# A change to a kernel

A Trainium2 kernel in raw Bass for eight cores. Each change is traced through the code before it is run; then its result is given, and at the end why.

## The inputs

From the reference program:

~~~python
kernel_name = 'mk_prb_d1_jaxref_2048_58958e'
def setup_inputs(seed: int = 0):
    np.random.seed(seed)
    _w = jnp.asarray
    def _L0_attn_setup():
        import jax, jax.numpy as jnp
        import numpy as np
        H = 64
        P = 64
        HID = 2048
        N = 128
        G_ = 1
        LC = 256
        K = 4
        INTER = 2 * HID
        CONV_DIM = INTER + 2 * G_ * N
        PROJ = INTER + CONV_DIM + H
        EPS = 1e-05
        def segment_sum(x):
            T = x.shape[-1]
            xe = jnp.broadcast_to(x[..., None], x.shape + (T,))
            mask_lo = jnp.tril(jnp.ones((T, T), dtype=bool), -1)
            xe = jnp.where(mask_lo, xe, 0.0)
            seg = jnp.cumsum(xe, axis=-2)
            mask = jnp.tril(jnp.ones((T, T), dtype=bool), 0)
            return jnp.where(mask, seg, -jnp.inf)
        key = jax.random.key(seed)
        ks = jax.random.split(key, 4)
        B, S = (4, 1024)
        return {'hidden_states': jax.random.normal(ks[0], (B, S, HID), jnp.float32), 'in_proj_w': jax.random.normal(ks[1], (HID, PROJ), jnp.float32) * 0.02, 'in_proj_b': jnp.zeros((PROJ,), jnp.float32), 'conv_w': jax.random.normal(ks[2], (CONV_DIM, K), jnp.float32) * 0.2, 'dt_bias': jnp.ones((H,), jnp.float32), 'A_log': jnp.log(jnp.arange(1, H + 1, dtype=jnp.float32)), 'D': jnp.ones((H,), jnp.float32), 'norm_weight': jnp.ones((INTER,), jnp.float32), 'out_proj_w': jax.random.normal(ks[3], (INTER, HID), jnp.float32) * 0.02, 'out_proj_b': jnp.zeros((HID,), jnp.float32)}
    _L0_attn_in = _L0_attn_setup()
    def _L0_ffn_setup():
        import jax, jax.numpy as jnp
        import numpy as np
        E, TOPK, H, I = (8, 2, 2048, 4096)
        SOFTCAP = 30.0
        key = jax.random.key(seed)
        ks = jax.random.split(key, 5)
        s = 1.0 / np.sqrt(H)
        si = 1.0 / np.sqrt(I)
        return {'hidden_states': jax.random.normal(ks[0], (4, 2048, H), jnp.float32), 'w_gate': jax.random.normal(ks[1], (H, E), jnp.float32) * s, 'w1': jax.random.normal(ks[2], (E, H, I), jnp.float32) * s, 'w3': jax.random.normal(ks[3], (E, H, I), jnp.float32) * s, 'w2': jax.random.normal(ks[4], (E, I, H), jnp.float32) * si}
    _L0_ffn_in = _L0_ffn_setup()
    _d = {
        "L0_attn_hidden_states": _L0_attn_in["hidden_states"],
        "L0_attn_in_proj_w": _L0_attn_in["in_proj_w"],
        "L0_attn_in_proj_b": _L0_attn_in["in_proj_b"],
        "L0_attn_conv_w": _L0_attn_in["conv_w"],
        "L0_attn_dt_bias": _L0_attn_in["dt_bias"],
        "L0_attn_A_log": _L0_attn_in["A_log"],
        "L0_attn_D": _L0_attn_in["D"],
        "L0_attn_norm_weight": _L0_attn_in["norm_weight"],
        "L0_attn_out_proj_w": _L0_attn_in["out_proj_w"],
        "L0_attn_out_proj_b": _L0_attn_in["out_proj_b"],
        "L0_ffn_w_gate": _L0_ffn_in["w_gate"],
        "L0_ffn_w1": _L0_ffn_in["w1"],
        "L0_ffn_w3": _L0_ffn_in["w3"],
        "L0_ffn_w2": _L0_ffn_in["w2"],
    }
    _x0 = _d["L0_attn_hidden_states"]
    _d["L0_attn_hidden_states"] = jax.random.normal(jax.random.fold_in(jax.random.key(seed), 1), (4, 2048, 2048), dtype=_x0.dtype)
    del _x0
    return _d
~~~

## The kernel

This version passes the check below. Parts that the changes do not touch are left out, as marked.

~~~python
import numpy as np
from collections import namedtuple
from contextlib import ExitStack
import concourse.bacc as bacc
import concourse.bass as bass
import concourse.mybir as mybir
from concourse.bass_utils import run_bass_kernel_spmd
F32 = mybir.dt.float32
BF16 = mybir.dt.bfloat16
I32 = mybir.dt.int32
ALU = mybir.AluOpType
AF = mybir.ActivationFunctionType
AX = mybir.AxisListType
D = 2048
TPC = 1024
H = 64
KCV = 4
INTER = 4096
CONV = 4352
NCT = 34
NK = 16
NFT = 32
EPS = 1e-5
NBT = [8, 8, 6, 4, 4, 3, 3, 2]
NSP = 3
HBT = [4, 4, 3]
NTILE = sum(NBT)
ORDER = [3, 4, 5, 6, 0, 1, 2, 7]
NSMALL = 4
EW = [128 * (HBT[r] if r < NSP else NBT[r]) for r in range(8)]
NPS = [2 if r < NSP else 1 for r in range(8)]
RING = 6
def before(r, count):
    return sum(count[q] for q in ORDER[:ORDER.index(r)])
def small(r):
    return ORDER.index(r) < NSMALL
TB0 = [before(r, NBT) for r in range(8)]
Job = namedtuple("Job", "kind main ft u0 nu q s")
XI = 24
def projection_jobs():
    jobs, u, q, s = [], 0, 0, 0
    def add(kind, main, ft, nu, conv, staged):
        nonlocal u, q, s
        jobs.append(Job(kind, main, ft, u, nu, q if conv else None, s if staged else None))
        u, q, s = u + nu, q + int(conv), s + int(staged)
# ... lines 46 to 48 left out
    for ft in range(NFT):
# ... lines 50 to 54 left out
    for ft in range(NFT):
        add("hs", 1, ft, 2, True, True)
    for ft in range(NFT):
        add("gate", 1, ft, 2, False, True)
    return jobs
JOBS = projection_jobs()
JH = [3 + ft if ft < XI else 6 + ft for ft in range(NFT)]
JDT, JB, JC = XI + 3, XI + 4, XI + 5
CONVS = [job for job in JOBS if job.q is not None]
WR = 6
N2, NPRE = 38, 42
SLOT_OF = {n: (n - NPRE + 1) * 176 // (len(JOBS) - NPRE) - 1 for n in range(NPRE, len(JOBS))}
JOB_AT = {slot: n for n, slot in SLOT_OF.items()}
class Own:
    def __init__(self, eng, sem):
        self.eng, self.sem, self.n = eng, sem, 0
    def mark(self, inst):
        inst.then_inc(self.sem, 1)
        self.n += 1
    def settle(self):
        self.eng.wait_ge(self.sem, self.n)
    def step(self, inst):
        self.mark(inst)
        self.settle()
def build_nc():
    nc = bacc.Bacc("TRN2", target_bir_lowering=False)
    es = ExitStack()
    def din(name, shape):
        return nc.dram_tensor(name, list(shape), F32, kind="ExternalInput").ap()
    def dint(name, shape, dtype):
        return nc.dram_tensor(name, list(shape), dtype, kind="Internal").ap()
# ... lines 86 to 112 left out
    o_out = nc.dram_tensor("o_out", [TPC, D], F32, kind="ExternalOutput").ap()
# ... lines 114 to 118 left out
    sg_d = dint("sg_d", (NFT, 128, TPC), BF16)
    tab_d = dint("tab_d", (NTILE * 128, 4), F32)
    w1_rows = w1_t.rearrange("e t p c -> (e t p) c")
    w3_rows = w3_t.rearrange("e t p c -> (e t p) c")
    w2_rows = w2_t.rearrange("e t h p c -> (e t h p) c")
    def sbt(name, shape, dtype=F32):
        return es.enter_context(nc.sbuf_tensor(name, list(shape), dtype)).ap()
    def sem(name):
        return es.enter_context(nc.semaphore(name))
    def sems(name, n):
        return [sem(f"{name}{i}") for i in range(n)]
    id128b = sbt("id128b", (128, 128), BF16)
    id128fs = sbt("id128fs", (128, 128))
    id64fs = sbt("id64fs", (64, 64))
    onesf = sbt("onesf", (64, 128))
    trib = sbt("trib", (128, 128), BF16)
    onesb = sbt("onesb", (128, 128), BF16)
    selb = sbt("selb", (128, 32), BF16)
    maskb = sbt("maskb", (128, 128), BF16)
    rtc = sbt("rtc", (128, 112))
    convw = sbt("convw", (128, NCT * KCV))
    prev3 = sbt("prev3", (128, NCT * 3))
    sb_ba = sbt("sb_ba", (128, NCT))
    w3ba = sbt("w3ba", (128, NCT))
    sb_bg = sbt("sb_bg", (128, NFT))
    sb_dexp = sbt("sb_dexp", (128, 32))
    sb_nw = sbt("sb_nw", (128, 32))
    sb_hm = sbt("sb_hm", (128, 1))
    sb_wg = sbt("sb_wg", (128, NK * 8), BF16)
    sb_badt = sbt("sb_badt", (64, 1))
    sb_dtb = sbt("sb_dtb", (64, 1))
    aneg = sbt("aneg", (64, 1))
    epsc = sbt("epsc", (128, 1))
    bnst = sbt("bnst", (128, 2 * 24))
    lnst = sbt("lnst", (128, 2 * 4))
    rstd = sbt("rstd", (128, 8))
    decv = sbt("decv", (64, 8))
    bah = sbt("bah", (128, 1))
    rec = sbt("rec", (128, 16, 4))
    sidx = sbt("sidx", (128, 16), I32)
    cntI = sbt("cntI", (128, 16), I32)
    slotT = sbt("slotT", (128, NTILE, 4))
    tokI = sbt("tokI", (128, NTILE), I32)
    destI = sbt("destI", (128, 4 * NTILE), I32)
    gateS = sbt("gateS", (128, NTILE))
    widx = sbt("widx", (128, 256), I32)
    MEM = 50688
    mem = es.enter_context(nc.sbuf_tensor("mem", [128, MEM], F32))
    def sf(o, n, parts=128):
        return mem.ap()[0:parts, o:o + n]
    def sb(o, n, parts=128):
        return mem.ap().bitcast(BF16)[0:parts, 2 * o:2 * o + n]
    x0 = [sb(k * 512, TPC) for k in range(NK)]
    x1 = [sb(8192 + k * 512, TPC) for k in range(NK)]
    Kept = namedtuple("Kept", "ebT wT decB apart bT cm gt s0")
    def kept(o):
        return Kept(sf(o, 512), sf(o + 512, 512), sf(o + 1024, 512),
                    [sb(o + 1536 + i * 512, TPC) for i in range(2)], sb(o + 2560, TPC),
                    sb(o + 3072, TPC), sf(o + 3584, 1024), sf(o + 4608, INTER))
    ebT, wT, decB, apart, bT, cm, gt, s0 = kept(16384)
    kept_p, kept_s = sf(16384, 8704), sf(15872, 8704)
    sk = kept(15872)
    ln_x = [sf(26112 + i * D, D) for i in range(3)]
# ... lines 182 to 192 left out
    def w_buf(n):
        return wring[n % WR] if n < N2 else wring[(n - N2) % 2]
    bch = sb(41992, TPC)
    dtp, dtv, acum, wex, tmpd = (sf(42504 + i * 1024, 1024, 64) for i in range(5))
    tmp2 = sf(47624, 1024, 64)
    a16 = [sb(48648 + i * 512, TPC, 64) for i in range(3)]
    yT_large = [sf(24576 + i * 1024, 1024) for i in range(2)]
    yT_small = [sf(20480 + i * 512, 512) for i in range(2)]
    xgs = [sb(26624 + i * 1024, 2048) for i in range(3)]
    rows_large = [sf(29696 + i * 4096, 4096) for i in range(2)]
    rows_small = [sf(21504 + i * 2048, 2048) for i in range(2)]
    s1_large = [sb(37888 + i * 256, 512) for i in range(2)]
    s1_small = [sb(25600 + i * 256, 512) for i in range(2)]
    ring = [sb(38400 + i * 2048, 4096) for i in range(RING)]
    def xg_half(r, b):
        w = EW[r] * NPS[r]
        return sb((8192 if small(r) else 0) + b * 4 * w, 8 * w)
    def xg(r, k):
        w = EW[r] * NPS[r]
        return sb((8192 if small(r) else 0) + k * w // 2, w)
    def h_tile(r, it):
        w = EW[r] * NPS[r]
        return sb((12288 if small(r) else 8192) + it * w // 2, w)
    def yTb(r, b):
        return (yT_small if small(r) else yT_large)[b]
    def rowsb(r, b):
        return (rows_small if small(r) else rows_large)[b]
    def s1b(r, b):
        return (s1_small if small(r) else s1_large)[b]
    eb = [[sf((i * 2 + j) * 512, 512) for j in range(2)] for i in range(2)]
    hsg = [sb(2048, 4096), sb(12288, 4096)]
    sgg = [sb(4096, 4096), sb(6144, 4096)]
    sbf = [[sb(o + c * 256, 512) for c in range(8)] for o in (8192, 29696)]
    hsw = [sb(10240 + i * 256, 512) for i in range(4)]
    sst = [sf(11264 + i * 512, 512) for i in range(2)]
    stmp = sf(14336, 512)
    eax = [sf(14848 + i * 512, 512) for i in range(2)]
    hsT = [sb(24576 + i * 2048, 4096) for i in range(2)]
    mt = [sb(28672 + i * 256, 512) for i in range(2)]
    sq = [sb(29184 + i * 256, 512) for i in range(2)]
    y1 = [sf(31744 + i * 512, 512) for i in range(2)]
    yt = [sf(32768 + i * 512, 512) for i in range(2)]
    xgr = [sb(34304 + ft * 512, TPC) for ft in range(NFT)]
    woc = [sb(i * 8192, 16384) for i in range(2)]
    xr = [sf(16384 + i * 512, 512) for i in range(2)]
    ya = [sf(17408 + i * 512, 512) for i in range(2)]
    yb = [sf(18432 + i * 512, 512) for i in range(2)]
    ob = [sf(19456 + i * 512, 512) for i in range(2)]
    bo_s = sf(20480, D)
    psb = [es.enter_context(nc.psum_tensor(f"psb{i}", [128, 512], F32)) for i in range(8)]
    def psf(i, n=512, p=128):
        return psb[i].ap()[0:p, 0:n]
    def psh(i, n=1024, p=128):
        return psb[i].ap().bitcast(BF16)[0:p, 0:n]
    cs_ld, cg_ld, cs_ms, aneg_ex, cs_dv, tb_in = (sem(n) for n in (
# ... lines 248 to 252 left out
        "rt_mm", "rt_th", "rt_mx", "rt_ex", "rt_mask", "rt_cnt", "rt_rec"))
    tb_sc, tb_ld, tb_idx = (sem(n) for n in ("tb_sc", "tb_ld", "tb_idx"))
    wr_ld, wr2_ld, st_sp = sems("wr_ld", WR), sems("wr2_ld", 2), sems("st_sp", 3)
    dt_mm, dt_ln, dt_rdy, pj_mm, pj_ev, cv_rdy, bc_rdy, st_rdy = (sem(n) for n in (
        "dt_mm", "dt_ln", "dt_rdy", "pj_mm", "pj_ev", "cv_rdy", "bc_rdy", "st_rdy"))
    sc_ac, sc_df, sc_ex, sc_w, tm_tr, tm_ev, bt_tr, bt_ev, ht_tr, tw_ev, u0_mm, s0_ev = (
        sem(n) for n in ("sc_ac", "sc_df", "sc_ex", "sc_w", "tm_tr", "tm_ev", "bt_tr", "bt_ev",
                         "ht_tr", "tw_ev", "u0_mm", "s0_ev"))
    ap_rdy, ap_ld, g_mm, g_ev, dc_mm, dc_ev = (sem(n) for n in (
        "ap_rdy", "ap_ld", "g_mm", "g_ev", "dc_mm", "dc_ev"))
    sv_st, sv_ld = sem("sv_st"), sem("sv_ld")
    hg_ld, sg_ld = sems("hg_ld", 2), sems("sg_ld", 2)
    sa_mm, er_act, ea_act, mt_rdy, yd_mm, yo_mm, y1_rdy, yt_rdy, ys_rdy, xg_rdy = (
        sem(n) for n in ("sa_mm", "er_act", "ea_act", "mt_rdy", "yd_mm", "yo_mm", "y1_rdy",
                         "yt_rdy", "ys_rdy", "xg_rdy"))
    hx_tr, hx_ev, hw_rdy, us_mm, dk_rdy, ss_rdy, sb_rdy, sq_rdy, ss_mm = (sem(n) for n in (
        "hx_tr", "hx_ev", "hw_rdy", "us_mm", "dk_rdy", "ss_rdy", "sb_rdy", "sq_rdy", "ss_mm"))
    rs_act, rs_rdy, op_mm, op_ev, bo_ld = (sem(n) for n in (
        "rs_act", "rs_rdy", "op_mm", "op_ev", "bo_ld"))
    wo_ld, xr_ld, o_st = sems("wo_ld", 4), sems("xr_ld", 2), sems("o_st", 2)
    xz_rdy = sem("xz_rdy")
    fw_ld, xg_ld, sc_st = sems("fw_ld", RING), sems("xg_ld", 3), sems("sc_st", 2)
    ti_tr, ti_ev6, ti_ev7, fa_mm, fa_act, fa_ev, fb_mm, fb_ev, to_tr, to_ev = (
        sem(n) for n in ("ti_tr", "ti_ev6", "ti_ev7", "fa_mm", "fa_act", "fa_ev",
                         "fb_mm", "fb_ev", "to_tr", "to_ev"))
    dv_own, ac_own, gp_own = sem("dv_own"), sem("ac_own"), sem("gp_own")
    NCS = 12
    NTG = [(NBT[r] + 3) // 4 for r in range(8)]
# ... lines 281 to 283 left out
    TO_ALL, FB_ALL = 16 * sum(NTG), 16 * sum(NPS)
    NU = JOBS[-1].u0 + 2
    U2 = JOBS[N2].u0
    def pj_bank(u):
        return u % 3 if u < U2 else u % 2
    def pairs(r):
        return 2 if small(r) else 3
    def pair_bank(r, q):
        return 2 + 2 * (q % 2) if small(r) else 2 * (q % 3)
    def down_bank(r, q):
        return 2 + q % 4 if small(r) else q % 6
    def spills(s):
        return len([i for i in range(NFT, s + 1) if i % 3 == s % 3])
    def sync_program(sp_):
        def halo_load(i):
            sp_.dma_start(out=ln_x[i % 3], in_=x_halo[i * 128:(i + 1) * 128, :]
                          ).then_inc(ln_ld[i % 3], 16)
# ... lines 301 to 324 left out
        for i in range(3):
            for hh in range(2):
                sp_.dma_start(out=apart[hh][i * 32:(i + 1) * 32, :],
                              in_=a16[i][hh * 32:(hh + 1) * 32, :]).then_inc(ap_ld, 16)
        for job in JOBS:
            if job.s is None or not job.main:
# ... lines 331 to 349 left out
        sp_.wait_ge(fb_mm, FB0[7])
        sp_.wait_ge(ti_ev6, NTILE)
        sp_.wait_ge(ti_ev7, NTILE)
        sp_.dma_start(out=kept_s, in_=sv_d).then_inc(sv_ld, 16)
        for g in range(8):
            if g >= 2:
                sp_.wait_ge(xg_rdy, 8 * (g - 1))
            sp_.dma_start(out=hsg[g % 2].rearrange("p (f t) -> p f t", f=4),
                          in_=hs_d[4 * g:4 * g + 4, :, :].rearrange("f p t -> p f t")
                          ).then_inc(hg_ld[g % 2], 16)
            sp_.dma_start(out=sgg[g % 2].rearrange("p (f t) -> p f t", f=4),
                          in_=sg_d[4 * g:4 * g + 4, :, :].rearrange("f p t -> p f t")
                          ).then_inc(sg_ld[g % 2], 16)
        sp_.wait_ge(xg_rdy, 64)
        sp_.wait_ge(sc_st[0], 32 * NTILE)
        sp_.wait_ge(sc_st[1], 32 * NTILE)
        sp_.dma_start(out=bo_s, in_=bo_b).then_inc(bo_ld, 16)
        for n in range(34):
# ... lines 368 to 381 left out
    def gpsimd_program(gp):
# ... lines 383 to 399 left out
        for n in range(N2):
# ... lines 401 to 403 left out
            if n == N2 - 3:
                gp.wait_ge(tb_in, 16)
                gp.wait_ge(rt_rec, 1)
                for j in range(16):
                    gp.indirect_dma_start(
                        out=tab_d, out_offset=bass.IndirectOffsetOnAxis(ap=sidx[:, j:j + 1], axis=0),
                        in_=rec[:, j, :], in_offset=None).then_inc(tb_sc, 16)
        def ring_free(n):
            r, s = ORDER[n // 48], n % 48
            if s < 32:
                gp.wait_ge(fa_mm, FP0[r] + (s + 1) * NPS[r])
            else:
                gp.wait_ge(fb_mm, FB0[r] + (s - 31) * NPS[r])
# ... lines 417 to 432 left out
        def gather(r, t):
            n = TB0[r] + t
            if n >= 3:
                gp.wait_ge(ti_tr, 2 * (n - 2))
            gp.indirect_dma_start(
                out=xgs[n % 3], out_offset=None, in_=xn_d,
                in_offset=bass.IndirectOffsetOnAxis(ap=tokI[:, n:n + 1], axis=0),
                bounds_check=TPC - 1, oob_is_err=False).then_inc(xg_ld[n % 3], 16)
        def scatter(r, c):
            gp.wait_ge(to_ev, TO0[r] + 4 * (c + 1) * NTG[r])
            for t in range(NBT[r]):
                n = TB0[r] + t
                gp.indirect_dma_start(
                    out=y2_quart,
                    out_offset=bass.IndirectOffsetOnAxis(ap=destI[:, c * NTILE + n:c * NTILE + n + 1],
                                                         axis=0),
                    in_=rowsb(r, c % 2)[:, t * 512:(t + 1) * 512], in_offset=None,
                    bounds_check=8 * TPC - 1, oob_is_err=False).then_inc(sc_st[c % 2], 16)
        job_weights(38)
        gp.wait_ge(dc_ev, 1)
# ... lines 453 to 469 left out
        for i, r in enumerate(ORDER):
            for s in range(48):
                if i > 0 or s >= RING:
                    expert_weights(i * 48 + s)
                if i < 7 and s == 24:
                    for t in range(min(3, NBT[ORDER[i + 1]])):
                        gather(ORDER[i + 1], t)
                if i < 7 and s == 37:
                    for t in range(3, NBT[ORDER[i + 1]]):
                        gather(ORDER[i + 1], t)
                if i * 48 + s + 1 in JOB_AT:
                    job_weights(JOB_AT[i * 48 + s + 1])
                if s == 43:
                    scatter(r, 0)
                if s == 47:
                    scatter(r, 1)
                if i >= 1 and s == 2:
                    scatter(ORDER[i - 1], 2)
                if i >= 1 and s == 5:
                    scatter(ORDER[i - 1], 3)
        scatter(7, 2)
        scatter(7, 3)
        def weigh(g, c):
            n = 7 * g + c
            gp.wait_ge(hx_ev, 4 * g + c // 2 + 1)
            if n >= 4:
                gp.wait_ge(us_mm, n - 3)
            gp.tensor_tensor(hsw[n % 4].rearrange("p (h d) -> p h d", h=8),
                             hsT[g % 2][:, c * 512:(c + 1) * 512].rearrange("p (h d) -> p h d", h=8),
                             sk.wT[:, c * 64 + g * 8:c * 64 + g * 8 + 8].unsqueeze(2).to_broadcast(
                                 [128, 8, 64]),
                             op=ALU.mult).then_inc(hw_rdy, 1)
        def decay(g, c):
            n = 7 * g + c
            if n >= 1:
                gp.wait_ge(ss_rdy, n)
            s_in = sk.s0[:, g * 512:(g + 1) * 512] if c == 0 else sst[c % 2]
            gp.tensor_tensor(stmp.rearrange("p (h d) -> p h d", h=8),
                             s_in.rearrange("p (h d) -> p h d", h=8),
                             sk.decB[:, c * 64 + g * 8:c * 64 + g * 8 + 8].unsqueeze(2).to_broadcast(
                                 [128, 8, 64]),
                             op=ALU.mult).then_inc(dk_rdy, 1)
        gp.wait_ge(sv_ld, 16)
        for c in range(7):
            weigh(0, c)
            if c < 6:
                decay(0, c)
        for u in range(64):
            g, k = u // 8, u % 8
            if k == 0:
                decay(g, 6)
            if g < 7:
                if k >= 2:
                    decay(g + 1, k - 2)
                if k % 2 == 1:
                    weigh(g + 1, k - 1)
                    if k < 7:
                        weigh(g + 1, k)
            gp.wait_ge(y1_rdy, u + 1)
            gp.wait_ge(yt_rdy, u + 1)
            gp.tensor_tensor(yt[u % 2], yt[u % 2], y1[u % 2], op=ALU.add).then_inc(ys_rdy, 1)
        gp.wait_ge(xg_rdy, 64)
        gp.wait_ge(ss_mm, 64)
        for dc in range(4):
            if dc >= 2:
                gp.wait_ge(op_mm, 8 * (dc - 1))
            for i in range(8):
                gp.dma_start(out=woc[dc % 2][:, i * 2048:(i + 1) * 2048], in_=wo_t[dc, i, :, :]
                             ).then_inc(wo_ld[(dc % 2) * 2 + i // 4], 16)
    def tensor_program(pe):
        pe.wait_ge(cg_ld, 80)
        pe.wait_ge(cs_ms, 1)
        def rows_norm(i):
            pe.wait_ge(ln_nrm, i + 1)
            src, bank = (ln_bf[i % 2], 3) if i < 8 else (ln_bfm, 6)
            for g in range(2):
                if i >= 1:
                    pe.wait_ge((ln_ev3, ln_ev4)[g], i)
                for j in range(8):
                    m = pe.transpose(psh(bank + g)[:, j * 128:(j + 1) * 128],
                                     src[:, (g * 8 + j) * 128:][:, 0:128], id128b)
                m.then_inc(ln_tr, 1)
        def router_scores():
            pe.wait_ge(ln_ev3, 16)
            pe.wait_ge(ln_ev4, 16)
            for t in range(8):
                for k in range(NK):
                    m = pe.matmul(psf(7)[:, t * 8:(t + 1) * 8],
                                  x0[k][:, t * 128:(t + 1) * 128],
                                  sb_wg[:, k * 8:(k + 1) * 8],
                                  start=(k == 0), stop=(k == NK - 1))
            m.then_inc(rt_mm, 1)
        def router_counts():
            pe.wait_ge(rt_mask, 1)
            pe.wait_ge(rt_th, 1)
            pe.matmul(psf(7)[:, 0:64], trib, rmaskb, start=True, stop=True)
            pe.matmul(psf(7)[:, 64:128], onesb, rmaskb, start=True, stop=True).then_inc(rt_cnt, 1)
        for i in range(8):
            rows_norm(i)
# ... lines 569 to 602 left out
        def halo_rows(ft):
            pe.wait_ge(st_rdy, ft + 1)
            if ft >= 2:
                pe.wait_ge(tw_ev, ft - 1)
            for i in range(8):
                m = pe.transpose(psh(3 + ft % 2)[:, i * 128:(i + 1) * 128],
                                 st[ft % 3][:, i * 128:(i + 1) * 128], id128b)
            m.then_inc(ht_tr, 1)
        def halo_state(g):
            pe.wait_ge(tw_ev, 4 * g + 4)
            if g >= 1:
                pe.wait_ge(s0_ev, g)
            for i in range(8):
                m = pe.matmul(psf(5), bTh[:, i * 128:(i + 1) * 128],
                              hswh[g % 2][:, i * 512:(i + 1) * 512],
                              start=(i == 0), stop=(i == 7))
            m.then_inc(u0_mm, 1)
# ... lines 620 to 631 left out
        for ft in range(2, NFT):
# ... lines 633 to 671 left out
            if ft == XI + 6:
                pe.wait_ge(g_ev, 2)
                pe.matmul(psf(6), onesf, dtv[:, 0:512], start=True, stop=True).then_inc(dc_mm, 1)
        project(38)
        halo_rows(30)
# ... lines 677 to 709 left out
        def rows_out(r, dt_i):
            pe.wait_ge(fb_ev, FB0[r] + (dt_i + 1) * NPS[r])
            for g in range(NTG[r]):
                n = TO0[r] + dt_i * NTG[r] + g
                if n >= 2:
                    pe.wait_ge(to_ev, n - 1)
                for t in range(g * 4, min(g * 4 + 4, NBT[r])):
                    m = pe.transpose(psf(6 + n % 2)[:, (t % 4) * 128:(t % 4 + 1) * 128],
                                     yTb(r, dt_i % 2)[:, t * 128:(t + 1) * 128], id128fs)
                m.then_inc(to_tr, 1)
# ... lines 720 to 770 left out
        def spread(u):
            g, hf, j = u // 8, (u % 8) // 4, u % 4
            if u >= 1:
                pe.wait_ge(er_act, 2 * u)
                pe.wait_ge(ea_act, u)
            h0 = 8 * g + 2 * j
            a_t = sk.apart[h0 // 32][:, hf * 512:(hf + 1) * 512]
            for hh in range(2):
                q = h0 % 32 + hh
                pe.matmul(psf(hh), selb[:, q:q + 1].to_broadcast([128, 128]), a_t,
                          start=True, stop=False)
                pe.matmul(psf(hh), id128b, maskb.unsqueeze(1).to_broadcast([128, 4, 128]),
                          start=False, stop=True).then_inc(sa_mm, 1)
            for hh in range(2):
                q = h0 % 32 + hh
                m = pe.matmul(psb[2].ap()[hh * 64:(hh + 1) * 64, :],
                              selb[:, q:q + 1].to_broadcast([128, 64]), a_t,
                              start=True, stop=True)
            m.then_inc(sa_mm, 1)
        def hs_rows(g, cc):
            n = 4 * g + cc
            pe.wait_ge(hg_ld[g % 2], 16 * (g // 2 + 1))
            if n >= 1:
                pe.wait_ge(hx_ev, n)
            for c in (2 * cc, 2 * cc + 1):
                for j in range(4):
                    m = pe.transpose(psh(5)[:, (c % 2) * 512 + j * 128:][:, 0:128],
                                     hsg[g % 2][:, j * 1024 + c * 128:][:, 0:128], id128b)
            m.then_inc(hx_tr, 1)
        def state_in(g, c):
            n = 7 * g + c
            pe.wait_ge(hw_rdy, n + 1)
            if n >= 1:
                pe.wait_ge(ss_rdy, n)
            pe.matmul(psf(6), sk.bT[:, c * 128:(c + 1) * 128], hsw[n % 4], start=True, stop=True
                      ).then_inc(us_mm, 1)
        def squares(u):
            hf = (u % 8) // 4
            pe.wait_ge(sq_rdy, u + 1)
            for c in range(4):
                m = pe.matmul(psf(7)[:, hf * 4 + c:hf * 4 + c + 1],
                              sq[u % 2][:, c * 128:(c + 1) * 128], onesb[:, 0:1],
                              start=(u == 0 and c == 0), stop=(u == 63 and c == 3))
            m.then_inc(ss_mm, 1)
        pe.wait_ge(fb_ev, FB_ALL)
        pe.wait_ge(to_ev, TO_ALL)
        pe.wait_ge(sv_ld, 16)
        spread(0)
        for cc in range(4):
            hs_rows(0, cc)
        for c in range(6):
            state_in(0, c)
        for u in range(64):
            g, k = u // 8, u % 8
            hf, j = k // 4, k % 4
            if u < 63:
                spread(u + 1)
            if k == 0:
                state_in(g, 6)
            if g < 7:
                if k % 2 == 0:
                    hs_rows(g + 1, k // 2)
                if k >= 2:
                    state_in(g + 1, k - 2)
            pe.wait_ge(sb_rdy, 8 * g + hf * 4 + 4)
            if u >= 1:
                pe.wait_ge(yt_rdy, u)
            for c4 in range(4):
                c = hf * 4 + c4
                m = pe.matmul(psf(4)[:, c4 * 128:(c4 + 1) * 128],
                              sbf[g % 2][c][:, j * 128:(j + 1) * 128],
                              sk.cm[:, c * 128:(c + 1) * 128], start=True, stop=True)
            m.then_inc(yo_mm, 1)
            if u >= 1:
                pe.wait_ge(y1_rdy, u)
            for hh in range(2):
                pe.wait_ge(mt_rdy, 2 * u + hh + 1)
                for c4 in range(4):
                    c = hf * 4 + c4
                    m = pe.matmul(psb[3].ap()[hh * 64:(hh + 1) * 64, c4 * 128:(c4 + 1) * 128],
                                  hsT[g % 2][:, c * 512 + j * 128 + hh * 64:][:, 0:64],
                                  mt[hh][:, c4 * 128:(c4 + 1) * 128], start=True, stop=True)
            m.then_inc(yd_mm, 1)
            if u >= 2:
                squares(u - 2)
        squares(62)
        squares(63)
        pe.wait_ge(y1_rdy, 64)
        for n in range(32):
            dc, t = n // 8, n % 8
            if n >= 4:
                pe.wait_ge(op_ev, n - 3)
            for ft in range(NFT):
                if t == 0 and ft % 16 == 0:
                    pe.wait_ge(wo_ld[(dc % 2) * 2 + ft // 16], 64 * (dc // 2 + 1))
                m = pe.matmul(psf(n % 4), xgr[ft][:, t * 128:(t + 1) * 128],
# ... lines 867 to 869 left out
    def scalar_program(ac):
        own = Own(ac, ac_own)
        def ln_root(i):
            ls = lnst[:, (i % 2) * 4:(i % 2) * 4 + 4]
            ac.wait_ge(ln_va, i + 1)
            ac.activation(ls[:, 2:3], ls[:, 1:2], AF.Sqrt, bias=epsc).then_inc(ln_sq, 1)
# ... lines 876 to 889 left out
        def ln_columns(t):
            xt = sb((8192 if t < 8 else 0) + 4096, 8 * TPC).rearrange("p (k c) -> p k c", k=8)
            ac.wait_ge(ln_tr, 2 * t + 2)
            ac.activation(xt[:, :, (t % 8) * 128:(t % 8 + 1) * 128],
                          psh(4 if t < 8 else 7).rearrange("p (k c) -> p k c", k=8), AF.Identity
                          ).then_inc(ln_ev4, 1)
# ... lines 896 to 904 left out
        def softplus(main):
            ac.wait_ge(dt_mm, 2 * main + 2)
            for hf in range(2):
                own.mark(ac.activation(dtp[:, hf * 512:(hf + 1) * 512], psf(6 + hf, 512, 64),
                                       AF.Identity, bias=sb_badt))
            own.settle()
            own.step(ac.activation(dtv, dtp, AF.Abs))
            own.step(ac.activation(dtv, dtv, AF.Exp, scale=-1.0))
            ac.activation(dtv, dtv, AF.Ln, bias=1.0).then_inc(dt_ln, 1)
# ... lines 914 to 932 left out
        def stage_free(s):
            if s >= 3 + NFT:
                ac.wait_ge(st_sp[s % 3], 16 * spills(s - 3))
            elif s >= 3:
                ac.wait_ge(ht_tr, s - 2)
        def silu(job):
            ac.wait_ge(cv_rdy, job.q + 1)
            if job.kind == "hs":
                stage_free(job.s)
                ac.activation(st[job.s % 3], acc[job.q % 2], AF.Silu).then_inc(st_rdy, 1)
            elif job.kind == "B":
                if job.main:
                    ac.wait_ge(bt_tr, 1)
                ac.activation(bch, acc[job.q % 2], AF.Silu).then_inc(bc_rdy, 1)
            else:
                ac.activation(cm, acc[job.q % 2], AF.Silu).then_inc(bc_rdy, 1)
        def halo_state(g):
            ac.wait_ge(u0_mm, g + 1)
            ac.activation(s0[:, g * 512:(g + 1) * 512], psf(5), AF.Identity, scale=sb_hm
                          ).then_inc(s0_ev, 1)
# ... lines 953 to 961 left out
        for ft in range(NFT):
# ... lines 963 to 973 left out
            if ft == 1:
                ac.wait_ge(bt_tr, 1)
                ac.activation(bTh, psh(3), AF.Identity).then_inc(bt_ev, 1)
            if ft >= 7 and ft % 4 == 3:
                halo_state(ft // 4 - 1)
# ... lines 979 to 996 left out
            if ft == XI + 4:
                ac.wait_ge(bt_tr, 2)
                ac.activation(bT, psh(7), AF.Identity).then_inc(bt_ev, 1)
            if ft == XI + 5:
                ac.wait_ge(g_mm, 1)
# ... lines 1002 to 1022 left out
        def rows_in(r):
            for t in range(NBT[r]):
                n = TB0[r] + t
                ac.wait_ge(ti_tr, 2 * n + 1)
                ac.activation(xg_half(r, 0).rearrange("p (k c) -> p k c", k=8)
                              [:, :, t * 128:(t + 1) * 128],
                              psh(6).rearrange("p (k c) -> p k c", k=8), AF.Identity
                              ).then_inc(ti_ev6, 1)
# ... lines 1031 to 1055 left out
        def decays(u):
            g, hf, j = u // 8, (u % 8) // 4, u % 4
            h0 = 8 * g + 2 * j
            for hh in range(2):
                ac.wait_ge(sa_mm, 3 * u + hh + 1)
                if u >= 2:
                    ac.wait_ge(mt_rdy, 2 * (u - 2) + hh + 1)
                for c4 in range(4):
                    q = (hf * 4 + c4) * 64 + h0 + hh
                    e = ac.activation(eb[u % 2][hh][:, c4 * 128:(c4 + 1) * 128],
                                      psf(hh)[:, c4 * 128:(c4 + 1) * 128], AF.Exp,
                                      bias=sk.ebT[:, q:q + 1])
                e.then_inc(er_act, 1)
            ac.wait_ge(sa_mm, 3 * u + 3)
            if u >= 2:
                ac.wait_ge(yt_rdy, u - 1)
            ac.activation(eax[u % 2], psf(2), AF.Exp).then_inc(ea_act, 1)
        def hs_rows(g, cc):
            ac.wait_ge(hx_tr, 4 * g + cc + 1)
            ac.activation(hsT[g % 2][:, cc * 1024:(cc + 1) * 1024], psh(5), AF.Identity
                          ).then_inc(hx_ev, 1)
        def state_copy(g, c):
            if c == 0:
                s_in = sk.s0[:, g * 512:(g + 1) * 512]
            else:
                s_in = sst[c % 2]
                ac.wait_ge(ss_rdy, 7 * g + c)
            if g == 1 and c == 0:
                ac.wait_ge(sc_st[0], 32 * NTILE)
            ac.activation(sbf[g % 2][c], s_in, AF.Identity).then_inc(sb_rdy, 1)
        def square(u):
            g, hf, j = u // 8, (u % 8) // 4, u % 4
            ac.wait_ge(xg_rdy, u + 1)
            if u >= 2:
                ac.wait_ge(ss_mm, u - 1)
            ac.activation(sq[u % 2], xgr[4 * g + j][:, hf * 512:(hf + 1) * 512], AF.Square
                          ).then_inc(sq_rdy, 1)
        ac.wait_ge(sv_ld, 16)
        decays(0)
        for cc in range(4):
            hs_rows(0, cc)
        for c in range(7):
            state_copy(0, c)
        for u in range(64):
            g, k = u // 8, u % 8
            if u < 63:
                decays(u + 1)
            if g < 7 and k % 2 == 0:
                hs_rows(g + 1, k // 2)
            if u >= 1:
                square(u - 1)
            if k == 0:
                state_copy(g, 7)
            elif g < 7:
                state_copy(g + 1, k - 1)
        square(63)
        ac.wait_ge(ss_mm, 64)
        ac.activation(rstd, psf(7, 8), AF.Sqrt, bias=epsc, scale=1.0 / INTER).then_inc(rs_act, 1)
    def vector_program(ve):
        own = Own(ve, dv_own)
# ... lines 1116 to 1118 left out
        def e8(ap_):
            return ap_.rearrange("p (i e) -> p i e", e=8)
        def over_e(ap_):
            return ap_.unsqueeze(2).to_broadcast([128, 8, 8])
        def over_i(ap_):
            return ap_.unsqueeze(1).to_broadcast([128, 8, 8])
        th, ex, pr, v, oh1, oh2, off, tot, sl, t1, m1, m2, sm, pe_, pr_, po = rts
        iota = rtc[:, 0:8]
        def router_max():
            ve.wait_ge(rt_th, 1)
            own.step(ve.reduce_max(sm[:, 0:8], e8(th), axis=AX.X))
            ve.tensor_tensor(e8(ex), e8(th), over_e(sm[:, 0:8]), op=ALU.subtract).then_inc(rt_mx, 1)
        def router_choice():
            ve.wait_ge(rt_ex, 1)
# ... lines 1133 to 1217 left out
        def ln_factors(t):
            ls = lnst[:, (t % 2) * 4:(t % 2) * 4 + 4]
            ve.wait_ge(ln_sq, t + 1)
            own.step(ve.reciprocal(ls[:, 2:3], ls[:, 2:3]))
            ve.scalar_tensor_tensor(ls[:, 3:4], ls[:, 0:1], -1.0, ls[:, 2:3], op0=ALU.mult,
                                    op1=ALU.mult).then_inc(ln_sc, 1)
        def ln_columns(t):
            xt = sb(8192 if t < 8 else 0, 8 * TPC).rearrange("p (k c) -> p k c", k=8)
            ve.wait_ge(ln_tr, 2 * t + 1)
            ve.tensor_copy(xt[:, :, (t % 8) * 128:(t % 8 + 1) * 128],
                           psh(3 if t < 8 else 6).rearrange("p (k c) -> p k c", k=8)
                           ).then_inc(ln_ev3, 1)
        for i in range(10):
            if i < 8:
                ln_stats(i)
            if 1 <= i <= 8:
                ln_factors(i - 1)
            if i >= 2:
                ln_columns(i - 2)
        ve.wait_ge(cs_ld, 16 * NCS)
        ve.wait_ge(aneg_ex, 1)
        ve.tensor_scalar(aneg, aneg, -1.0, None, op0=ALU.mult)
        ve.tensor_tensor(sb_badt, sb_badt, sb_dtb, op=ALU.add)
        ve.tensor_tensor(w3ba, sb_ba, convw.rearrange("p (c k) -> p c k", k=4)[:, :, 3],
                         op=ALU.mult).then_inc(cs_dv, 1)
        ve.tensor_tensor(bah, sb_ba[:, 33:34], sb_hm, op=ALU.mult).then_inc(cs_dv, 1)
        ve.wait_ge(ln_nrm, 8)
        for b in range(2):
            own.mark(ve.memset(xb[b][:, 0:3], 0.0))
        own.settle()
        def dt_sum(main):
            ve.wait_ge(dt_ln, main + 1)
            ve.scalar_tensor_tensor(dtp, dtp, 0.0, dtv, op0=ALU.max, op1=ALU.add
                                    ).then_inc(dt_rdy, 1)
            ve.wait_ge(dt_rdy, main + 1)
        def conv(job):
# ... lines 1254 to 1258 left out
            else:
                own.mark(ve.tensor_scalar(pv, xb[b][:, 1024:1027], sb_hm, None, op0=ALU.mult))
            for k in range(3):
                c = ve.scalar_tensor_tensor(acc[b], xb[b][:, k:k + 1024],
# ... lines 1263 to 1267 left out
        def halo_rows(ft):
            g = ft // 4
            ve.wait_ge(ht_tr, ft + 1)
            if g >= 2 and ft % 4 == 0:
                ve.wait_ge(u0_mm, g - 1)
            out = hswh[g % 2].rearrange("p (i f) -> p i f", i=8)[:, :, (ft % 4) * 128:][:, :, 0:128]
            ve.tensor_tensor(out.rearrange("p i (h d) -> p i h d", h=2),
                             psh(3 + ft % 2).rearrange("p (i h d) -> p i h d", i=8, h=2),
                             whT.rearrange("p (i h) -> p i h", i=8)[:, :, 2 * ft:2 * ft + 2]
                             .unsqueeze(3).to_broadcast([128, 8, 2, 64]),
                             op=ALU.mult).then_inc(tw_ev, 1)
        dt_sum(0)
        own.step(ve.tensor_scalar(tmpd, dtp, aneg, None, op0=ALU.mult))
# ... lines 1281 to 1286 left out
        ve.tensor_tensor(wex, wex, dtp, op=ALU.mult).then_inc(sc_w, 1)
# ... lines 1288 to 1292 left out
        for ft in range(2, NFT):
# ... lines 1294 to 1335 left out
            if ft == XI + 3:
                ve.wait_ge(tm_tr, 2)
                ve.wait_ge(xn_st, 128)
                ve.tensor_copy(ebT, psf(6)).then_inc(tm_ev, 1)
                ve.tensor_copy(wT, psf(7)).then_inc(tm_ev, 1)
            if ft == XI + 6:
                ve.wait_ge(dc_mm, 1)
# ... lines 1343 to 1361 left out
        def rows_in(r):
            for t in range(NBT[r]):
                n = TB0[r] + t
                ve.wait_ge(ti_tr, 2 * n + 2)
                ve.tensor_copy(xg_half(r, 1).rearrange("p (k c) -> p k c", k=8)
                               [:, :, t * 128:(t + 1) * 128],
                               psh(7).rearrange("p (k c) -> p k c", k=8)).then_inc(ti_ev7, 1)
        def rows_out(r, dt_i):
            c = dt_i // 4
            if dt_i % 4 == 0:
# ... lines 1372 to 1374 left out
                if c >= 2 or r != ORDER[0]:
                    ve.wait_ge(sc_st[c % 2], 32 * TB0[r] + (16 * NBT[r] if c >= 2 else 0))
            rows = rowsb(r, c % 2).rearrange("p (t d) -> p t d", d=512)
            for g in range(NTG[r]):
# ... lines 1379 to 1388 left out
        for i, r in enumerate(ORDER):
            w = EW[r]
            if i == NSMALL:
                ve.wait_ge(sc_st[0], 32 * TB0[r])
                ve.wait_ge(sc_st[1], 32 * TB0[r])
            for it in range(NFT):
                if i == 0 and it == 16:
                    ve.wait_ge(sv_st, 16)
                for h in range(NPS[r]):
# ... lines 1398 to 1402 left out
                n = JOB_AT.get(i * 48 + it)
                if n is not None and JOBS[n].kind == "hs":
                    conv(JOBS[n])
            if i < 7:
                rows_in(ORDER[i + 1])
            for dt_i in range(16):
                if dt_i >= 1:
                    rows_out(r, dt_i - 1)
                n = JOB_AT.get(i * 48 + 32 + dt_i)
                if n is not None and JOBS[n].kind == "hs":
                    conv(JOBS[n])
            rows_out(r, 15)
        def state_sum(g, c):
            n = 7 * g + c
            ve.wait_ge(us_mm, n + 1)
            ve.wait_ge(dk_rdy, n + 1)
            if 8 * g + c >= 1:
                ve.wait_ge(sb_rdy, 8 * g + c)
            ve.tensor_tensor(sst[(c + 1) % 2], stmp, psf(6), op=ALU.add).then_inc(ss_rdy, 1)
        def gate(u):
            g, hf, j = u // 8, (u % 8) // 4, u % 4
            ft = 4 * g + j
            ve.wait_ge(ys_rdy, u + 1)
            ve.wait_ge(sg_ld[g % 2], 16 * (g // 2 + 1))
            ve.scalar_tensor_tensor(xgr[ft][:, hf * 512:(hf + 1) * 512], yt[u % 2],
                                    sb_nw[:, ft:ft + 1],
                                    sgg[g % 2][:, j * 1024 + hf * 512:][:, 0:512],
                                    op0=ALU.mult, op1=ALU.mult).then_inc(xg_rdy, 1)
        ve.wait_ge(sv_ld, 16)
        ve.wait_ge(sc_st[0], 32 * NTILE)
        ve.wait_ge(sc_st[1], 32 * NTILE)
        for c in range(6):
            state_sum(0, c)
        for u in range(64):
            g, k = u // 8, u % 8
            hf, j = k // 4, k % 4
            for hh in range(2):
                ve.wait_ge(er_act, 2 * u + hh + 1)
                if u >= 1:
                    ve.wait_ge(yd_mm, u)
                ve.tensor_tensor(mt[hh], eb[u % 2][hh], sk.gt[:, hf * 512:(hf + 1) * 512],
                                 op=ALU.mult).then_inc(mt_rdy, 1)
            if u >= 1:
                gate(u - 1)
            ve.wait_ge(yo_mm, u + 1)
            ve.wait_ge(ea_act, u + 1)
            ve.tensor_tensor(yt[u % 2], psf(4), eax[u % 2], op=ALU.mult).then_inc(yt_rdy, 1)
            if k == 0:
                state_sum(g, 6)
            elif k >= 2 and g < 7:
                state_sum(g + 1, k - 2)
            ve.wait_ge(yd_mm, u + 1)
            ve.scalar_tensor_tensor(y1[u % 2], hsg[g % 2][:, j * 1024 + hf * 512:][:, 0:512],
                                    sb_dexp[:, 4 * g + j:4 * g + j + 1], psf(3),
                                    op0=ALU.mult, op1=ALU.add).then_inc(y1_rdy, 1)
        gate(63)
        ve.wait_ge(rs_act, 1)
        own.step(ve.reciprocal(rstd, rstd))
        ve.wait_ge(bo_ld, 16)
        for n in range(32):
            dc, t = n // 8, n % 8
            ve.wait_ge(op_mm, n + 1)
            ve.wait_ge(xr_ld[n % 2], 48 * (n // 2 + 1))
            if n >= 2:
                ve.wait_ge(o_st[n % 2], 16 * (n // 2))
            own.step(ve.scalar_tensor_tensor(ob[n % 2], psf(n % 4), rstd[:, t:t + 1], xr[n % 2],
                                             op0=ALU.mult, op1=ALU.add))
# ... lines 1470 to 1481 left out
def _prep_static(inputs):
    f = np.float32
    W = np.ascontiguousarray
# ... lines 1485 to 1493 left out
    def tile_cols(w, nct):
        return W(w.reshape(NK, 128, nct, 128).transpose(2, 1, 0, 3)
                 .reshape(nct, 128, NK * 128))
# ... lines 1497 to 1560 left out
~~~

## The check

Each version is built for the chip and then run in the instruction-level simulator with its race detector on. The run must end, and the outputs must be finite and agree with the reference within bounds. A version can fail by a data race, a semaphore race, a deadlock, NaN or inf, wrong values, a read of memory that it has not written, or a refusal by the build. The simulator fills memory that was never written with NaN and refuses most reads of bytes that still belong to an earlier tile. The race detector takes semaphore waits and drains, with what follows from them, as order. Queue order serves between TensorE's matmuls and transposes, except in the row-tile case below; on another engine it does not order a compute instruction's write after an earlier compute instruction's read, whatever the distance. It also counts as data races, when nothing orders them, two engines on one PSUM bank and 32-partition quadrant, reads included; two matmuls from different row tiles of one tiling mode into one bank and quadrant; and two Pool instructions in which different Q7 cores both read or both write the same 16 partitions, the cores being counted from each operand's start partition. A wait on an engine's compute instruction covers its earlier compute instructions. Most reads of SBUF or PSUM bytes last written under another tensor's name are refused, padding included.

## Change 1, to the kernel above

~~~diff
--- before.py
+++ after.py
@@ -143,6 +143,8 @@
     sb_bg = sbt("sb_bg", (128, NFT))
     sb_dexp = sbt("sb_dexp", (128, 32))
     sb_nw = sbt("sb_nw", (128, 32))
+    d_part = sbt("d_part", (128, 3 * 32))
+    d_low = sbt("d_low", (128, 32), BF16)
     sb_hm = sbt("sb_hm", (128, 1))
     sb_wg = sbt("sb_wg", (128, NK * 8), BF16)
     sb_badt = sbt("sb_badt", (64, 1))
@@ -223,14 +225,14 @@
     hsg = [sb(2048, 4096), sb(12288, 4096)]
     sgg = [sb(4096, 4096), sb(6144, 4096)]
     sbf = [[sb(o + c * 256, 512) for c in range(8)] for o in (8192, 29696)]
-    hsw = [sb(10240 + i * 256, 512) for i in range(4)]
+    hsw = [sb(10240 + i * 512, 1024) for i in range(2)]
+    dg = [[sb(33792 + i * 192 + p * 64, 128) for p in range(3)] for i in range(2)]
     sst = [sf(11264 + i * 512, 512) for i in range(2)]
     stmp = sf(14336, 512)
     eax = [sf(14848 + i * 512, 512) for i in range(2)]
     hsT = [sb(24576 + i * 2048, 4096) for i in range(2)]
     mt = [sb(28672 + i * 256, 512) for i in range(2)]
     sq = [sb(29184 + i * 256, 512) for i in range(2)]
-    y1 = [sf(31744 + i * 512, 512) for i in range(2)]
     yt = [sf(32768 + i * 512, 512) for i in range(2)]
     xgr = [sb(34304 + ft * 512, TPC) for ft in range(NFT)]
     woc = [sb(i * 8192, 16384) for i in range(2)]
@@ -262,9 +264,9 @@
         "ap_rdy", "ap_ld", "g_mm", "g_ev", "dc_mm", "dc_ev"))
     sv_st, sv_ld = sem("sv_st"), sem("sv_ld")
     hg_ld, sg_ld = sems("hg_ld", 2), sems("sg_ld", 2)
-    sa_mm, er_act, ea_act, mt_rdy, yd_mm, yo_mm, y1_rdy, yt_rdy, ys_rdy, xg_rdy = (
+    sa_mm, er_act, ea_act, mt_rdy, yd_mm, yo_mm, y1_rdy, yt_rdy, dg_rdy, xg_rdy = (
         sem(n) for n in ("sa_mm", "er_act", "ea_act", "mt_rdy", "yd_mm", "yo_mm", "y1_rdy",
-                         "yt_rdy", "ys_rdy", "xg_rdy"))
+                         "yt_rdy", "dg_rdy", "xg_rdy"))
     hx_tr, hx_ev, hw_rdy, us_mm, dk_rdy, ss_rdy, sb_rdy, sq_rdy, ss_mm = (sem(n) for n in (
         "hx_tr", "hx_ev", "hw_rdy", "us_mm", "dk_rdy", "ss_rdy", "sb_rdy", "sq_rdy", "ss_mm"))
     rs_act, rs_rdy, op_mm, op_ev, bo_ld = (sem(n) for n in (
@@ -489,16 +491,14 @@
                     scatter(ORDER[i - 1], 3)
         scatter(7, 2)
         scatter(7, 3)
-        def weigh(g, c):
-            n = 7 * g + c
-            gp.wait_ge(hx_ev, 4 * g + c // 2 + 1)
-            if n >= 4:
-                gp.wait_ge(us_mm, n - 3)
-            gp.tensor_tensor(hsw[n % 4].rearrange("p (h d) -> p h d", h=8),
-                             hsT[g % 2][:, c * 512:(c + 1) * 512].rearrange("p (h d) -> p h d", h=8),
-                             sk.wT[:, c * 64 + g * 8:c * 64 + g * 8 + 8].unsqueeze(2).to_broadcast(
-                                 [128, 8, 64]),
-                             op=ALU.mult).then_inc(hw_rdy, 1)
+        def d_diagonal(u):
+            ft = 4 * (u // 8) + u % 4
+            if u >= 2:
+                gp.wait_ge(yd_mm, u - 1)
+            for p in range(3):
+                m = gp.tensor_scalar(dg[u % 2][p], id128b, d_part[:, p * 32 + ft:p * 32 + ft + 1],
+                                     None, op0=ALU.mult)
+            m.then_inc(dg_rdy, 1)
         def decay(g, c):
             n = 7 * g + c
             if n >= 1:
@@ -510,24 +510,18 @@
                                  [128, 8, 64]),
                              op=ALU.mult).then_inc(dk_rdy, 1)
         gp.wait_ge(sv_ld, 16)
-        for c in range(7):
-            weigh(0, c)
-            if c < 6:
-                decay(0, c)
+        for c in range(6):
+            decay(0, c)
+        gp.wait_ge(sc_st[1], 32 * NTILE)
+        d_diagonal(0)
         for u in range(64):
             g, k = u // 8, u % 8
+            if u < 63:
+                d_diagonal(u + 1)
             if k == 0:
                 decay(g, 6)
-            if g < 7:
-                if k >= 2:
-                    decay(g + 1, k - 2)
-                if k % 2 == 1:
-                    weigh(g + 1, k - 1)
-                    if k < 7:
-                        weigh(g + 1, k)
-            gp.wait_ge(y1_rdy, u + 1)
-            gp.wait_ge(yt_rdy, u + 1)
-            gp.tensor_tensor(yt[u % 2], yt[u % 2], y1[u % 2], op=ALU.add).then_inc(ys_rdy, 1)
+            if g < 7 and k >= 2:
+                decay(g + 1, k - 2)
         gp.wait_ge(xg_rdy, 64)
         gp.wait_ge(ss_mm, 64)
         for dc in range(4):
@@ -791,7 +785,7 @@
             n = 4 * g + cc
             pe.wait_ge(hg_ld[g % 2], 16 * (g // 2 + 1))
             if n >= 1:
-                pe.wait_ge(hx_ev, n)
+                pe.wait_ge(hw_rdy, n)
             for c in (2 * cc, 2 * cc + 1):
                 for j in range(4):
                     m = pe.transpose(psh(5)[:, (c % 2) * 512 + j * 128:][:, 0:128],
@@ -799,10 +793,11 @@
             m.then_inc(hx_tr, 1)
         def state_in(g, c):
             n = 7 * g + c
-            pe.wait_ge(hw_rdy, n + 1)
+            pe.wait_ge(hw_rdy, 4 * g + c // 2 + 1)
             if n >= 1:
                 pe.wait_ge(ss_rdy, n)
-            pe.matmul(psf(6), sk.bT[:, c * 128:(c + 1) * 128], hsw[n % 4], start=True, stop=True
+            pe.matmul(psf(6), sk.bT[:, c * 128:(c + 1) * 128],
+                      hsw[c // 2 % 2][:, (c % 2) * 512:(c % 2 + 1) * 512], start=True, stop=True
                       ).then_inc(us_mm, 1)
         def squares(u):
             hf = (u % 8) // 4
@@ -843,13 +838,17 @@
             m.then_inc(yo_mm, 1)
             if u >= 1:
                 pe.wait_ge(y1_rdy, u)
+            pe.wait_ge(dg_rdy, u + 1)
+            for p in range(3):
+                pe.matmul(psf(3), dg[u % 2][p], hsg[g % 2][:, j * 1024 + hf * 512:][:, 0:512],
+                          start=(p == 0), stop=False)
             for hh in range(2):
                 pe.wait_ge(mt_rdy, 2 * u + hh + 1)
                 for c4 in range(4):
                     c = hf * 4 + c4
                     m = pe.matmul(psb[3].ap()[hh * 64:(hh + 1) * 64, c4 * 128:(c4 + 1) * 128],
                                   hsT[g % 2][:, c * 512 + j * 128 + hh * 64:][:, 0:64],
-                                  mt[hh][:, c4 * 128:(c4 + 1) * 128], start=True, stop=True)
+                                  mt[hh][:, c4 * 128:(c4 + 1) * 128], start=False, stop=True)
             m.then_inc(yd_mm, 1)
             if u >= 2:
                 squares(u - 2)
@@ -1235,6 +1234,13 @@
             if i >= 2:
                 ln_columns(i - 2)
         ve.wait_ge(cs_ld, 16 * NCS)
+        d_rest = d_part[:, 64:96]
+        for p in range(3):
+            own.step(ve.tensor_copy(d_low, sb_dexp if p == 0 else d_rest))
+            own.step(ve.tensor_copy(d_part[:, p * 32:(p + 1) * 32], d_low))
+            if p < 2:
+                own.step(ve.tensor_tensor(d_rest, sb_dexp if p == 0 else d_rest,
+                                          d_part[:, p * 32:(p + 1) * 32], op=ALU.subtract))
         ve.wait_ge(aneg_ex, 1)
         ve.tensor_scalar(aneg, aneg, -1.0, None, op0=ALU.mult)
         ve.tensor_tensor(sb_badt, sb_badt, sb_dtb, op=ALU.add)
@@ -1419,10 +1425,22 @@
             if 8 * g + c >= 1:
                 ve.wait_ge(sb_rdy, 8 * g + c)
             ve.tensor_tensor(sst[(c + 1) % 2], stmp, psf(6), op=ALU.add).then_inc(ss_rdy, 1)
+        def weigh(g, cc):
+            n = 4 * g + cc
+            ve.wait_ge(hx_ev, n + 1)
+            if n >= 2:
+                q = n - 2
+                ve.wait_ge(us_mm, 7 * (q // 4) + min(2 * (q % 4) + 2, 7))
+            ve.tensor_tensor(hsw[cc % 2].rearrange("p (c h d) -> p c h d", c=2, h=8),
+                             psh(5).rearrange("p (c h d) -> p c h d", c=2, h=8),
+                             sk.wT.rearrange("p (c h) -> p c h", c=8)
+                             [:, 2 * cc:2 * cc + 2, g * 8:g * 8 + 8].unsqueeze(3).to_broadcast(
+                                 [128, 2, 8, 64]),
+                             op=ALU.mult).then_inc(hw_rdy, 1)
         def gate(u):
             g, hf, j = u // 8, (u % 8) // 4, u % 4
             ft = 4 * g + j
-            ve.wait_ge(ys_rdy, u + 1)
+            ve.wait_ge(y1_rdy, u + 1)
             ve.wait_ge(sg_ld[g % 2], 16 * (g // 2 + 1))
             ve.scalar_tensor_tensor(xgr[ft][:, hf * 512:(hf + 1) * 512], yt[u % 2],
                                     sb_nw[:, ft:ft + 1],
@@ -1432,7 +1450,10 @@
         ve.wait_ge(sc_st[0], 32 * NTILE)
         ve.wait_ge(sc_st[1], 32 * NTILE)
         for c in range(6):
+            if c % 2 == 0:
+                weigh(0, c // 2)
             state_sum(0, c)
+        weigh(0, 3)
         for u in range(64):
             g, k = u // 8, u % 8
             hf, j = k // 4, k % 4
@@ -1451,10 +1472,11 @@
                 state_sum(g, 6)
             elif k >= 2 and g < 7:
                 state_sum(g + 1, k - 2)
+            if k % 2 == 0 and g < 7:
+                weigh(g + 1, k // 2)
             ve.wait_ge(yd_mm, u + 1)
-            ve.scalar_tensor_tensor(y1[u % 2], hsg[g % 2][:, j * 1024 + hf * 512:][:, 0:512],
-                                    sb_dexp[:, 4 * g + j:4 * g + j + 1], psf(3),
-                                    op0=ALU.mult, op1=ALU.add).then_inc(y1_rdy, 1)
+            ve.wait_ge(yt_rdy, u + 1)
+            ve.tensor_tensor(yt[u % 2], yt[u % 2], psf(3), op=ALU.add).then_inc(y1_rdy, 1)
         gate(63)
         ve.wait_ge(rs_act, 1)
         own.step(ve.reciprocal(rstd, rstd))
~~~

### Trace

1. The diff, hunk by hunk.
- New SBUF tensors `d_part` (128×96 fp32, 384 B) and `d_low` (128×32 bf16, 64 B).
- `hsw` becomes two buffers of 1024 bf16 at 10240 and 10752; `dg` is six 128×128 bf16 tiles at 33792; `y1` is removed.
- Semaphore `ys_rdy` is replaced by `dg_rdy`.
- Pool: `weigh` and the final add are removed, `d_diagonal` is added, and a `sc_st[1]` wait is added.
- PE: `hs_rows` waits on `hw_rdy` instead of `hx_ev`; `state_in` waits on `4 * g + c // 2 + 1`; bank 3 receives three diagonal matmuls before the `mt` ones, which change to `start=False`.
- DVE: `sb_dexp` is split into three bf16 parts; a new `weigh(g, cc)` reads bank 5 and increments `hw_rdy`; `gate` waits on `y1_rdy`; the y1 instruction adds bank 3 into `yt`.

2. Space. `mem` is 50688·4 = 202752 B. The other printed tensors come to 7924 B: constants id128b to maskb 2368, rtc to w3ba 1672, the small vectors and sb_wg 664, bnst to bah 292, rec, sidx and cntI 384, slotT, tokI, destI and gateS 1520, widx 1024. With the added 448 B the sum is 211124 B against about 208 KiB. Rounding each small tensor up to 32 B adds a few hundred bytes and still fits. Some allocation lines are left out (182 to 192), so only the printed sum is settled.

3. Placement. `yt` ends at 33792, and `dg` covers 33792 to 33792+192+192 = 34176, below `xgr` at 34304. `rows_large[1]` (33792 to 37888) held these bytes and is read by scatters with `c % 2 == 1`. `gp.wait_ge(sc_st[1], 32 * NTILE)` precedes `d_diagonal(0)`, so those reads have landed. `hsw` keeps 10240 to 11264. DVE reaches its first `weigh` after both `sc_st` waits, hence after the last expert's down matmuls that read `h_tile`.

4. The split of D. p=0: `d_low` = bf16(D), part 0 = that value, `d_rest` = D − part 0. p=1: part 1 = bf16(rest), rest −= part 1. p=2: `d_low` is taken from `d_rest` before `d_part[:, 64:96]`, the same bytes, is overwritten. Each instruction is an `own.step`, so each result is complete before it is used. Three bf16 parts cover an fp32 D.

5. Bank 3. Is the accumulation sound? The p=0 matmul has `start=True` over 128 partitions and 512 columns, so it clears and then sets every bit. By those bits alone, p=1, p=2 and the eight 64-partition matmuls add to it. The Trainium skill's PSUM page says a matmul without the first flag adds where the bit is set. `pe.wait_ge(y1_rdy, u)` puts DVE's previous read of bank 3 before the new group. That closes the question of the bits and of DVE's read.

6. Reuse of `dg`: at u=2, `d_diagonal(2)` waits for `yd_mm` ≥ 1, which covers PE's reads of slot 0 at u=0. At u=63 it waits for 62. `dg_rdy` sits on the third write and covers the two before it. Sound.

7. `yt` is rewritten on DVE at u over the read in `gate(u-2)`. `gate(u-1)` waits for `y1_rdy` ≥ u, whose last increment is a DVE instruction issued after `gate(u-2)`; a wait on it covers that earlier read. Ordered.

8. Bank 5. ACT copies it and raises `hx_ev`, then DVE's `weigh` waits for `hx_ev` ≥ n+1 and reads. PE's next transposes wait for `hw_rdy` ≥ n, which implies both reads are over. No collision of engines. The `us_mm` guard for n=2 is q=0, min(2,7) = 2: both reads of slot 0. For n=5, q=3, min(8,7) = 7: state c=6 was the only reader. Counts match.

9. Does the prologue make progress with these waits? The PE order is unchanged: `spread(0)`, then `for cc in range(4): hs_rows(0, cc)`, then `for c in range(6): state_in(0, c)`. So hs_rows(0,1) needs hw_rdy ≥ 1, hs_rows(0,2) needs 2, hs_rows(0,3) needs 3, all before the first `state_in`, the only place that raises `us_mm`.
DVE's new order: `if c % 2 == 0: weigh(0, c // 2)`, then `state_sum(0, c)`.
- c=0: `weigh(0,0)` waits for hx_ev ≥ 1 (PE's hs_rows(0,0), then ACT) and raises hw_rdy to 1.
- `state_sum(0,0)` then waits `ve.wait_ge(us_mm, n + 1)`, that is us_mm ≥ 1.
- `weigh(0,1)`, the second `hw_rdy` increment, comes only at c=2, after `state_sum(0,0)` and `state_sum(0,1)`.

PE passes hs_rows(0,1) with hw_rdy = 1, and halts in hs_rows(0,2) on hw_rdy ≥ 2. us_mm is 0.

10. Could another program raise either semaphore? Pool's `weigh`, formerly an `hw_rdy` source, is deleted; no other printed line increments `hw_rdy`. `us_mm` is raised only in `state_in`. The old PE wait was on `hx_ev`, raised by ACT without DVE, which let all four row groups go ahead. So PE waits for DVE's second `weigh`, and DVE waits for PE's first `state_in`: a closed cycle, independent of timing. Furthermore, even past that point, `weigh(0,2)` needs us_mm ≥ 2 while PE's hs_rows(0,3) needs hw_rdy ≥ 3 before any `state_in`.

11. The others pile up behind: ACT stops in hs_rows(0,2) on hx_tr ≥ 3, and Pool in decay(0,1) on ss_rdy ≥ 1.

12. Operands: the Pool `tensor_scalar` uses SBUF only, with an fp32 [P,1] scalar and bf16 output; `weigh` has one PSUM input, bf16, and writes SBUF. Nothing printed gives the build cause to refuse, and no race was found on the way. The expected outcome is a deadlock in the prologue of the scan, certain on every schedule, before any output of this stage is made.

Verdict before the run: it deadlocks (chance of passing: 3 in 100).

### Result

The version deadlocked.

~~~text
DeadlockException: Deadlock detected!
simulate(): machine quiescent with 45 timeline(s) still parked — deadlock:
  core 0 I-10784: parked on SemWait { wait: SyncWait { sync_type: semaphore, id: 181, ant_name: Some("hx_tr"), wait_mode: sem_ge_imm, wait_value: Some(3), wait_reg: None }, receive_overhead_ns: 8 }
  core 0 I-260: parked on SemWait { wait: SyncWait { sync_type: semaphore, id: 180, ant_name: Some("xg_rdy"), wait_mode: sem_ge_imm, wait_value: Some(8), wait_reg: None }, receive_overhead_ns: 0 }
[cut]
~~~

## Why change 1 failed

Another version passed the same check. Against the failing version:

~~~diff
--- before.py
+++ after.py
@@ -811,10 +811,11 @@
         pe.wait_ge(to_ev, TO_ALL)
         pe.wait_ge(sv_ld, 16)
         spread(0)
-        for cc in range(4):
-            hs_rows(0, cc)
-        for c in range(6):
-            state_in(0, c)
+        hs_rows(0, 0)
+        for cc in range(3):
+            hs_rows(0, cc + 1)
+            state_in(0, 2 * cc)
+            state_in(0, 2 * cc + 1)
         for u in range(64):
             g, k = u // 8, u % 8
             hf, j = k // 4, k % 4
@@ -848,7 +849,8 @@
                     c = hf * 4 + c4
                     m = pe.matmul(psb[3].ap()[hh * 64:(hh + 1) * 64, c4 * 128:(c4 + 1) * 128],
                                   hsT[g % 2][:, c * 512 + j * 128 + hh * 64:][:, 0:64],
-                                  mt[hh][:, c4 * 128:(c4 + 1) * 128], start=False, stop=True)
+                                  mt[hh][:, c4 * 128:(c4 + 1) * 128], start=False,
+                                  stop=(c4 == 3))
             m.then_inc(yd_mm, 1)
             if u >= 2:
                 squares(u - 2)
@@ -1091,10 +1093,12 @@
                           ).then_inc(sq_rdy, 1)
         ac.wait_ge(sv_ld, 16)
         decays(0)
-        for cc in range(4):
-            hs_rows(0, cc)
-        for c in range(7):
-            state_copy(0, c)
+        hs_rows(0, 0)
+        for cc in range(3):
+            hs_rows(0, cc + 1)
+            state_copy(0, 2 * cc)
+            state_copy(0, 2 * cc + 1)
+        state_copy(0, 6)
         for u in range(64):
             g, k = u // 8, u % 8
             if u < 63:
@@ -1449,11 +1453,11 @@
         ve.wait_ge(sv_ld, 16)
         ve.wait_ge(sc_st[0], 32 * NTILE)
         ve.wait_ge(sc_st[1], 32 * NTILE)
-        for c in range(6):
-            if c % 2 == 0:
-                weigh(0, c // 2)
-            state_sum(0, c)
-        weigh(0, 3)
+        weigh(0, 0)
+        for cc in range(3):
+            weigh(0, cc + 1)
+            state_sum(0, 2 * cc)
+            state_sum(0, 2 * cc + 1)
         for u in range(64):
             g, k = u // 8, u % 8
             hf, j = k // 4, k % 4
~~~

In the prologue TensorE runs `for cc in range(4): hs_rows(0, cc)` before any `state_in`, and `hs_rows` now has `pe.wait_ge(hw_rdy, n)`. `hw_rdy` is raised only by VectorE's new `weigh`. VectorE does `weigh(0, 0)` (`hw_rdy` = 1), then `state_sum(0, 0)`, whose `ve.wait_ge(us_mm, n + 1)` wants 1. Only `state_in` raises `us_mm`, and TensorE has not reached it: it passes `hs_rows(0, 1)` and parks in `hs_rows(0, 2)` on `hw_rdy` ≥ 2. So `hx_tr` stays at 2, and ScalarE parks on `hx_tr` ≥ 3, as printed; the sync queue's `xg_rdy` ≥ 8 is the load for g = 2. The TensorE–VectorE pair itself is not in the printed part of the message, but the code fixes it.

The repair cures the cycle: TensorE issues `state_in(0, 0)` and `state_in(0, 1)` before `hs_rows(0, 2)`, VectorE issues `weigh(0, 1)` before `state_sum(0, 0)`, and ScalarE moves `state_copy(0, 0)` ahead of `hs_rows(0, 2)`, so `sb_rdy` reaches the 1 that `state_sum(0, 1)` needs.

In the earlier passing kernel `hs_rows` waited on `hx_ev`, which ScalarE raised without VectorE. The rule is the code's own waits: in-order streams with a closed semaphore cycle. A chip would hang too.

The trace in hindsight. The forecast was right. Steps 9 and 10 decided it: `hw_rdy` 1 against 2, `us_mm` 0 against 1. Step 11's "hx_tr ≥ 3" is the printed wait.

Step 2 is false: "the small vectors and sb_wg 664" is 660 B, so "7924 B" is 7920 and "211124 B" is 211120; it still fits, as the run got past the build. Step 2 left the hidden lines 182 to 192 open, as it said.

The result settles that the build accepted the new operands of step 12. The trace named no second fault.

To carry over. When a wait that frees a PSUM bank is moved to another engine's semaphore, walk the prologue of every engine in issue order and check that each count awaited is raised before its producer blocks on the waiter.
